# A change to a kernel

A Trainium2 kernel in Tile. Each change is traced through the code before it is run; then its result is given, and at the end why.

## The inputs

From the reference program:

~~~python
kernel_name = 'mk_adaln_d1_jaxref_r4_e2a5cf'
~~~

The reference program's inputs, by name, type and shape:

~~~text
L0_attn_hidden_states: float32 [4, 1024, 256]
L0_attn_Wq: float32 [1024, 256]
L0_attn_Wk: float32 [1024, 256]
L0_attn_Wv: float32 [1024, 256]
L0_attn_Wa: float32 [16, 256]
L0_attn_ba: float32 [16]
L0_attn_Wb: float32 [16, 256]
L0_attn_bb: float32 [16]
L0_attn_conv_q_w: float32 [1024, 1, 4]
L0_attn_conv_q_b: float32 [1024]
L0_attn_conv_k_w: float32 [1024, 1, 4]
L0_attn_conv_k_b: float32 [1024]
L0_attn_conv_v_w: float32 [1024, 1, 4]
L0_attn_conv_v_b: float32 [1024]
L0_attn_Wg: float32 [1024, 256]
L0_attn_bg: float32 [1024]
L0_attn_Wo: float32 [256, 1024]
L0_ffn_router_w: float32 [8, 256]
L0_ffn_w1: float32 [8, 512, 256]
L0_ffn_b1: float32 [8, 512]
L0_ffn_w2: float32 [8, 256, 512]
L0_ffn_b2: float32 [8, 256]
L0_c: float32 [4, 256]
L0_wmod: float32 [256, 1536]
~~~

## The kernel

This version passes the check below. Parts that the changes do not touch are left out, as marked.

~~~python
import heapq
from contextlib import ExitStack
import concourse.bass as bass
import concourse.tile as tile
from concourse import mybir
from concourse._compat import with_exitstack
F32 = mybir.dt.float32
I32 = mybir.dt.int32
U32 = mybir.dt.uint32
AF = mybir.ActivationFunctionType
ALU = mybir.AluOpType
AX = mybir.AxisListType
PSUM = bass.MemoryType.PSUM
B, D, C, NH, DH, KC = 4, 256, 1024, 16, 64, 4
HP = NH // 2
TC, TH, TE = 32, 16, 8
TP = 2 * TC
BL = 256
NE, NF = 8, 512
P = 128
CLIP = 5.0
SAFE = 4.99
SILU_MIN = -0.28
LN_EPS = 1e-5
NORM_EPS = 1e-12
GATE_MIN = 0.25
_C = {}
# ... lines 28 to 33 left out
C_COLS = _at
C_SHORT = P + NE
def by_batch(outside, rows):
    for h in range(2):
        for b in range(B):
            n, m = (h * B + b) * TH, (b * 2 + h) * TH
            yield outside[n : n + TH], rows[m : m + TH]
def modulation(tc, a, modt, run, modc=None):
    nc = tc.nc
    first = 6 - modt.shape[1]
    CA, GA, CB, GB = 1 - first, 2 - first, 4 - first, 5 - first
    n = P // (B * run)
    with tc.tile_pool(name="m_sb", bufs=1) as mp, tc.tile_pool(
        name="m_ps", bufs=2, space=PSUM
    ) as mps:
        wmod = mp.tile([P, 2, 6 * D], F32, name="wmod")
        nc.scalar.dma_start(wmod, a["wmod"])
        cT = mp.tile([P, 2, B], F32, name="cT")
        nc.sync.dma_start(cT, a["cT"])
        scT = mp.tile([P, 2, B], F32, name="scT")
        nc.scalar.activation(scT, cT, AF.Silu)
        scB = mp.tile([P, 2, n, B, run], F32, name="scB")
# ... lines 56 to 61 left out
        if modc is not None:
            ps = mps.tile([P, 2, 2, B], F32, name="ps_modc")
# ... lines 64 to 75 left out
        for g in range(first // 2, 3):
            ps = mps.tile([P, 512], F32, name="ps_mod")
# ... lines 78 to 88 left out
        for m in (GA, GB):
            sgn = mp.tile([P, D], F32, name=f"sgn{m}")
            nc.vector.tensor_scalar(sgn, modt[:, m], 0.0, 2.0, ALU.is_ge, ALU.mult)
            mag = mp.tile([P, D], F32, name=f"mag{m}")
# ... lines 93 to 98 left out
def layernorm(nc, modt, eps):
    def norm_mod(pool, x, shift, scale, name, eng=None):
        eng = eng or nc.vector
        st = pool.tile([P, 6], F32, name=f"{name}_st")
        nc.vector.bn_stats(st, x)
        mv = pool.tile([P, 2], F32, name=f"{name}_mv")
        nc.vector.bn_aggr(mv, st)
        rs = pool.tile([P, 1], F32, name=f"{name}_rs")
        nc.scalar.activation(rs, mv[:, 1:2], AF.Sqrt, bias=eps)
        nc.vector.reciprocal(rs, rs)
        h = pool.tile([P, D], F32, name=f"{name}_h")
# ... lines 110 to 115 left out
def adaln_block(ctx: ExitStack, tc: tile.TileContext, a: dict, out: bass.AP):
    nc = tc.nc
    nch = a["x"].shape[0]
    x1_dram = nc.dram_tensor("x1_scratch", [nch, P, D], F32, kind="Internal").ap()
    cst = ctx.enter_context(tc.tile_pool(name="cst", bufs=1))
    consts = cst.tile([P, C_SHORT], F32, name="consts")
    nc.sync.dma_start(consts, a["consts"][:, :C_SHORT])
    con = {k: consts[:, lo:hi] for k, (lo, hi) in _C.items() if hi <= C_SHORT}
    ones = cst.tile([P, P], F32, name="ones")
    nc.vector.memset(ones, 1.0)
    eps = cst.tile([P, 1], F32, name="eps")
    nc.vector.memset(eps, LN_EPS)
    modt = cst.tile([P, 4, D], F32, name="modt")
    modc = cst.tile([P, 2, 2, B], F32, name="modc")
    modulation(tc, a, modt, TC, modc)
    norm_mod = layernorm(nc, modt, eps)
    n_safe = cst.tile([1, 1], I32, name="n_safe")
# ... lines 133 to 139 left out
class Routes:
    def __init__(self, nc, pool, nch, con, ones):
        self.room = nch * P + BL
        dram = lambda name, shape: nc.dram_tensor(name, shape, F32, kind="Internal").ap()
# ... lines 144 to 147 left out
        self.of = pool.tile([P, nch, 2], F32, name="of_all")
        self.row = pool.tile([P, nch, 2], F32, name="row_all")
        self.dif = pool.tile([P, nch], F32, name="dif_all")
        self.next = pool.tile([P, NE], F32, name="next")
        nc.vector.tensor_scalar(self.next, con["iota8"], float(self.room), None, ALU.mult)
        self.before = pool.tile([P, P], F32, name="before")
        nc.vector.tensor_tensor_scan(self.before, ones, con["ident"], 0.0, ALU.mult, ALU.add)
        nc.vector.tensor_tensor(self.before, self.before, con["ident"], ALU.subtract)
        self.zero = pool.tile([P, D], F32, name="zero_row")
        nc.gpsimd.memset(self.zero, 0.0)
@with_exitstack
def chunks(ctx, tc, a, nch, con, ones, modt, modc, x1_dram, n_safe, rt):
    nc = tc.nc
    GA, SB, CB = 0, 1, 2
    ident, iota8 = con["ident"], con["iota8"]
    npair = nch // 2
    wp = ctx.enter_context(tc.tile_pool(name="c_w", bufs=1))
    bp = ctx.enter_context(tc.tile_pool(name="c_buf", bufs=1))
    s1 = ctx.enter_context(tc.tile_pool(name="c_one", bufs=1))
    s2 = ctx.enter_context(tc.tile_pool(name="c_two", bufs=2))
    s3 = ctx.enter_context(tc.tile_pool(name="c_thr", bufs=3))
    ps_c = ctx.enter_context(tc.tile_pool(name="c_psc", bufs=3, space=PSUM))
    ps_s = ctx.enter_context(tc.tile_pool(name="c_pss", bufs=1, space=PSUM))
    ps_g = ctx.enter_context(tc.tile_pool(name="c_psg", bufs=3, space=PSUM))
    E = mybir.EngineType
    ctx.enter_context(tc.manual_schedule(engines={E.PE, E.DVE, E.Activation, E.Pool}))
    clock = [0.0, 0]
    put_off = []
    def later(us, what):
        todo = [what]
        def now():
            while todo:
                todo.pop()()
        clock[1] += 1
        heapq.heappush(put_off, (clock[0] + us, clock[1], now))
        return now
    def advance(us):
        clock[0] += us
        while put_off and put_off[0][0] <= clock[0]:
            heapq.heappop(put_off)[2]()
    unread = [None] * 3
    def bank(shape, name):
        read = unread.pop(0)
        unread.append(None)
        if read is not None:
            read()
        return ps_g.tile(shape, F32, name=name, tag="g")
    half_p = lambda p: slice(p * 64, p * 64 + 64)
    quads = [slice(b * 32, b * 32 + 32) for b in range(B)]
    def weight(name, shape, eng):
        t = wp.tile(list(shape), F32, name=f"w_{name}")
        eng.dma_start(t, a[name])
        return t
# ... lines 201 to 204 left out
    w_o = wp.tile([P, HP, D], F32, name="w_o")
    b_gt = wp.tile([P, HP], F32, name="b_gt")
# ... lines 207 to 213 left out
    bias = wp.tile([1, 2, 2, 2, HP], F32, name="bias")
    for par in range(2):
        for s in range(2):
            nc.vector.tensor_copy(bias[:, s, :, par], b_ab[:, s])
    QC, KK, VC = 0, 1, 2
    S = bp.tile([P, B, HP, DH], F32, name="S")
    nc.gpsimd.memset(S, 0.0)
    eye = bp.tile([P, TH * (TC + 1) + 1], F32, name="eye")
# ... lines 222 to 224 left out
    zero = bp.tile([P, TC], F32, name="zero")
    nc.gpsimd.memset(zero, 0.0)
    root = bp.tile([P, TC], F32, name="root")
    nc.gpsimd.memset(root, -0.5)
    T_all = bp.tile([P, 4, TE * (TC + 1)], F32, name="T")
    nc.gpsimd.memset(T_all, 0.0)
    T = T_all.rearrange("p x y -> p (x y)")[:, : TC * TC].rearrange("p (s t) -> p s t", t=TC)
    T_blocks = T_all[:, :, : TE * TC].rearrange("p x (s t) -> p x s t", t=TC)
    T_diag = T_all.rearrange("p x y -> p (x y)")[:, : TC * TC : TC + 1]
    hT = [bp.tile([P, 2, 2, B, KC - 1 + TC], F32, name=f"hT{i}") for i in range(2)]
    nc.gpsimd.memset(hT[0][:, :, 0, :, : KC - 1], 0.0)
    worst = bp.tile([P, nch * 2], F32, name="worst")
    unsafe = bp.tile([P, 1], F32, name="unsafe")
    nc.vector.memset(unsafe, -SAFE)
    carry = bp.tile([P, 2, HP, B], F32, name="carry")
    nc.gpsimd.memset(carry, 0.0)
    def statistics(rows):
        n = len(rows)
        mv = s1.tile([P, n, 2], F32, name="mv", padded_shape=[P, 8, 2])
        for i, x in enumerate(rows):
            st = s1.tile([P, 6], F32, name="st")
            nc.vector.bn_stats(st, x)
            nc.vector.bn_aggr(mv[:, i], st)
        rs = s1.tile([P, n], F32, name="rs", padded_shape=[P, 8])
        nc.vector.tensor_scalar_add(rs, mv[:, :, 1], LN_EPS)
        nc.gpsimd.tensor_tensor(rs, rs, root[:, :n], ALU.pow)
        nm = s1.tile([P, n], F32, name="nm", padded_shape=[P, 8])
        nc.vector.scalar_tensor_tensor(nm, mv[:, :, 0], -1.0, rs, op0=ALU.mult, op1=ALU.mult)
        return lambda i: (rs[:, i : i + 1], nm[:, i : i + 1])
    def normed(x, stat, name):
        h = s2.tile([P, D], F32, name=f"{name}_h")
        nc.scalar.activation(h, x, AF.Identity, scale=stat[0], bias=stat[1])
        return h
    def modulated(h):
        nc.gpsimd.tensor_tensor(h, h, modt[:, CB], ALU.mult)
        nc.gpsimd.tensor_tensor(h, h, modt[:, SB], ALU.add)
        return h
    def route(c, h):
# ... lines 263 to 265 left out
        hT2 = s1.tile([P, 2, P], F32, name="hT2", tag="wA")
# ... lines 267 to 271 left out
        one = s1.tile([P, 2, NE], F32, name="one")
        both = s1.tile([P, NE], F32, name="both")
        def choose():
            lg = s1.tile([P, NE], F32, name="lg")
            nc.vector.tensor_copy(lg, ps_l)
            top = s1.tile([P, NE], F32, name="top")
            idx = s1.tile([P, NE], U32, name="idx")
# ... lines 279 to 295 left out
        def place():
            row = s1.tile([P, NE], F32, name="row")
# ... lines 298 to 301 left out
            at = s2.tile([P, 2], U32, name="at")
            nc.vector.tensor_copy(at, rt.row[:, c])
            def send():
                for k in range(2):
                    nc.gpsimd.indirect_dma_start(
                        out=rt.rows,
                        out_offset=bass.IndirectOffsetOnAxis(ap=at[:, k : k + 1], axis=0),
                        in_=h,
                        in_offset=None,
                    )
            later(3.0, send)
        placed = unread[-1] = later(1.0, place)
        yield
        placed()
    def routing(chunks, hs):
        for (c, _), h in zip(chunks, hs):
            yield from route(c, h)
    x_of = {}
    def load_x(c):
        x_of[c] = s3.tile([P, D], F32, name="x", bufs=9)
        for there, here in by_batch(a["x"][c], x_of[c]):
            nc.sync.dma_start(here, there)
    def load_kq(hp):
        w = s3.tile([P, 2, 2, P], F32, name="w_kq")
        for x, i in ((KK, 0), (QC, 1)):
            nc.sync.dma_start(w[:, :, i], a["w_qkv"][:, :, x, hp])
        return w
    def load_v(hp):
        w = s3.tile([P, 2, P], F32, name="w_v", bufs=2)
        nc.sync.dma_start(w, a["w_qkv"][:, :, VC, hp])
        wg = s3.tile([P, 2, P], F32, name="w_gt", bufs=2)
        for p in range(2):
            nc.sync.dma_start(wg[:, :, half_p(p)], a["w_g"][:, :, p, hp * DH : (hp + 1) * DH])
        return w, wg
    w_next = []
    def pre(g, r, after, new, before):
        h_t = hT[g % 2]
        yield next(before, 0)
        xs = []
# ... lines 341 to 355 left out
        for par in range(2):
            for dc in range(2):
                for b, q in enumerate(quads):
                    nc.tensor.matmul(
                        ps[q, :, :, par],
                        lhsT=h_t[:, dc, par, b, KC - 1 :],
                        rhs=w_ab[:, dc],
                        start=False,
# ... lines 364 to 366 left out
        ab_r = s1.tile([P, 2, 32], F32, name="ab_r")
# ... lines 368 to 372 left out
        kq = s2.tile([P, 2, HP, 2, B, TC], F32, name="kq")
        v = s2.tile([P, HP, 2, B, TC], F32, name="v")
        gate = s2.tile([P, HP, 2, B, TC], F32, name="gate")
        r["v"], r["gate"] = v, gate
        def project(w, x, hp, o):
            ps = bank([P, 2 * B, KC - 1 + TC], "ps_q")
            for dc in range(2):
                nc.tensor.matmul(
                    ps.rearrange("p y t -> p (y t)"),
                    lhsT=w[:, dc],
                    rhs=h_t[:, dc].rearrange("p x b t -> p (x b t)"),
                    start=(dc == 0),
                    stop=(dc == 1),
# ... lines 386 to 397 left out
        def silu(f):
            f = f.rearrange("p h x b t -> p (h x b t)")
            smooth.append(later(2.5, lambda: nc.scalar.activation(f, f, AF.Silu)))
# ... lines 401 to 426 left out
        def keys_and_queries():
            for hp in range(HP):
                w = w_next.pop(0)
                w_next.append(load_kq((hp + 2) % HP))
                for x, i in ((KK, 0), (QC, 1)):
                    project(w[:, :, i], x, hp, kq[:, i, hp])
                    if hp % 2:
                        silu(kq[:, i, hp - 1 : hp + 1])
                    yield 1.5
# ... lines 436 to 439 left out
        ab = s1.tile([P, 2, TC], F32, name="ab")
        nc.vector.transpose(ab.rearrange("p s t -> p (s t)"), ab_r.rearrange("p s n -> p (s n)"))
        al, be = ab[:, 0], ab[:, 1]
        arep = s1.tile([P, TC, TC], F32, name="arep")
# ... lines 444 to 448 left out
        gam = s1.tile([P, TC, TC], F32, name="gam")
# ... lines 450 to 460 left out
        dec = s1.tile([P, 32, TC], F32, name="dec", tag="arep")
# ... lines 462 to 476 left out
        kk_r = s1.tile([P, 32, TC], F32, name="kk_r")
        dq = s2.tile([P, 32, TC], F32, name="dq")
        by_p = lambda z: z.rearrange("q (p x h) t -> q p x h t", p=2, x=2)
        for par in range(2):
            for p in range(2):
                ps = bank([P, HP, 2, TC], "ps_kk")
                for hp in range(HP):
                    for b, q in enumerate(quads):
                        nc.tensor.matmul(
                            ps[q, hp],
                            lhsT=kq[half_p(p), 0, hp, par, b],
                            rhs=kq[half_p(p), :, hp, par, b],
                            start=True,
                            stop=True,
                        )
                nc.scalar.copy(by_p(kk_r)[:, p, par], ps[:, :, 0])
                nc.vector.tensor_tensor(
                    by_p(dq)[:, p, par], ps[:, :, 1], by_p(dec)[:, p, par], ALU.mult
                )
                yield 0.7
                yield next(rest)
        kk = s1.tile([P, TC, TC], F32, name="kk")
        nc.vector.transpose(kk, kk_r.rearrange("p n t -> p t n"))
        rk = s1.tile([P, TC], F32, name="rk")
        nc.vector.tensor_scalar_max(rk, diag(kk), NORM_EPS**2)
        nc.scalar.activation(rk, rk, AF.Sqrt)
        blocks = lambda z: [z[:, x * TH : (x + 1) * TH, x * TH : (x + 1) * TH] for x in range(2)]
        A_all = s1.tile([P, 2, TH * TH + TH], F32, name="A")
        A = A_all[:, :, : TH * TH].rearrange("p x (t s) -> p x t s", t=TH)
# ... lines 506 to 508 left out
        for x in range(2):
            nc.vector.tensor_tensor(
                A[:, x], blocks(gam)[x].rearrange("p s t -> p t s"), blocks(kk)[x], ALU.mult
            )
        kd = s1.tile([P, 32, TC], F32, name="kd", tag="gam")
        nc.gpsimd.tensor_tensor(kd, dec, kk_r, ALU.mult)
        yield 3.0
        yield next(rest)
        kend = [s3.tile([P, HP, 2, DH], F32, name="kend") for _ in range(2)]
        kmax = s1.tile([P, 32], F32, name="kmax")
        def rows_of_k(par, x):
            hs = slice(4 * x, 4 * x + 4)
            ps = bank([P, 4, 2, DH], "ps_kt")
            for i in range(4):
                nc.tensor.transpose(
                    ps[:, i].rearrange("q p j -> q (p j)"),
                    kq[:, 0, 4 * x + i, par].rearrange("q b t -> q (b t)"),
                    ident,
                )
            pick = lambda z: z.rearrange("q (p x h) -> q x h p", p=2, x=2)[:, par, hs]
            nc.vector.tensor_reduce(pick(kmax), ps, AX.X, ALU.max)
            nc.vector.tensor_tensor(
                kend[par][:, hs],
                ps,
                pick(dec[:, :, TC - 1]).unsqueeze(3).to_broadcast([P, 4, 2, DH]),
                ALU.mult,
            )
# ... lines 536 to 538 left out
        spread = s2.tile([P, 3, TC], F32, name="spread")
        nc.vector.tensor_tensor_scan(spread[:, 1], al, zero, 1.0, ALU.mult, ALU.add)
        nc.vector.scalar_tensor_tensor(
            spread[:, 0], spread[:, 1], -1.0, rk, op0=ALU.mult, op1=ALU.mult
        )
        nc.vector.tensor_copy(spread[:, 2], al)
        for b, q in enumerate(quads):
            nc.sync.dma_start(
                g_dram[g][:3, :, b].rearrange("w n t -> n w t"), spread[q]
            )
        w_t = s1.tile([P, TC], F32, name="w_t")
        nc.vector.tensor_tensor(w_t, be, rk, ALU.mult)
        wr = s1.tile([P, TC], F32, name="wr")
        nc.vector.tensor_tensor(wr, w_t, rk, ALU.mult)
        nc.vector.tensor_copy(T_diag, w_t)
        wA = s1.tile([P, 4, TE, TE], F32, name="wA")
# ... lines 555 to 566 left out
        def scaled(w):
            for par in range(2):
                sc = s1.tile([P, HP, B, TC], F32, name="sc", tag=("kk", "kk_r")[par])
                for p in range(2):
                    nc.sync.dma_start(
                        sc[half_p(p)].rearrange("q h b t -> q (h b t)"),
                        at_heads(g, w, p, par).partition_broadcast(DH),
                    )
                for h4 in range(0, HP, 4):
                    o = kq[:, w, h4 : h4 + 4, par]
                    nc.gpsimd.tensor_tensor(o, o, sc[:, h4 : h4 + 4], ALU.mult)
                if w == 1:
                    last = s3.tile([P, B, HP], F32, name="last")
                    nc.gpsimd.tensor_copy(last.rearrange("q b h -> q h b"), sc[:, :, :, TC - 1])
                    r["last"].append(last)
        for t in range(1, TE):
            prod = s1.tile([P, 4, t, t], F32, name="prod", padded_shape=[P, 4, TE, 2 * TE])
# ... lines 584 to 591 left out
            if t == 2:
                rows_of_k(1, 0)
                yield 1.4
                scaled(1)
            elif t == 4:
# ... lines 597 to 599 left out
                kmax_l = s1.tile([P, 32], F32, name="kmax_l")
# ... lines 601 to 608 left out
        for x in range(2):
            at = [slice(x * TH + y * TE, x * TH + (y + 1) * TE) for y in range(2)]
            prod = s1.tile([P, TE, TE, TE], F32, name="prod8", tag="prod")
# ... lines 612 to 617 left out
            X = s1.tile([P, TE, TE], F32, name="X")
# ... lines 619 to 625 left out
            prod = s1.tile([P, TE, TE, TE], F32, name="prod8", tag="prod")
# ... lines 627 to 635 left out
        Tt = s2.tile([P, 32, TC], F32, name="Tt")
        nc.vector.transpose(Tt.rearrange("p n t -> p t n"), T.rearrange("p s t -> p t s"))
        yield 2.0 + next(rest, 0)
        Tn = s1.tile([P, 32, TH], F32, name="Tn", tag="A", padded_shape=[P, 34, TH])
        nc.vector.transpose(Tn.rearrange("p n s -> p s n"), T[:, 0:TH])
        r_r = s1.tile([P, 32], F32, name="r_r")
        nc.vector.transpose(r_r, rk)
        Tr = s1.tile([P, 32, TH], F32, name="Tr")
# ... lines 644 to 651 left out
        def below():
            ps = bank([P, 32, TH], "ps_t1")
            for n in range(32):
                for q in quads:
                    nc.tensor.matmul(ps[q, n], lhsT=kd[q, n], rhs=Tn[q, n], start=True, stop=True)
                if n == 15:
                    yield 1.0
            low = s1.tile([P, 32, TH], F32, name="low", tag="prod")
# ... lines 660 to 673 left out
            for q in quads:
                top = slice(q.start, q.start + TH)
                nc.scalar.copy(Tt[top, :, TH:], ps[top])
            yield 1.0
        r["below"] = below()
    def at_heads(g, w, p, par, x=None):
        n, m = (p * 16 + par * 8, 8) if x is None else (p * 16 + par * 8 + 4 * x, 4)
        return g_dram[g][w, n : n + m].rearrange("n b t -> (n b t)")
    def to_channels(g, hs):
        h_t = hT[g % 2]
        if g > 0:
            nc.gpsimd.tensor_copy(h_t[:, :, 0, :, : KC - 1], hT[1 - g % 2][:, :, 1, :, TC:])
        ps = bank([P, 2, 2, B, TC], "ps_h")
        for par, h in enumerate(hs):
# ... lines 688 to 691 left out
        for dc in range(2):
            for b in range(B):
                nc.scalar.activation(
                    h_t[:, dc, :, b, KC - 1 :],
                    ps[:, dc, :, b],
                    AF.Identity,
# ... lines 698 to 700 left out
        later(3.0, lambda: nc.gpsimd.tensor_copy(h_t[:, :, 1, :, : KC - 1], h_t[:, :, 0, :, TC:]))
    def chunk(g, par, r, prev):
        kq, v, Tt, dq, kend = r["kq"], r["v"], r["Tt"], r["dq"], r["kend"][par]
        n_of = lambda p, hp: p * 16 + par * 8 + hp
        if prev:
            outputs(*prev)
        ps_z = [ps_c.tile([P, HP, DH], F32, name="ps_z", tag="c") for _ in range(2)]
        for hp in range(HP):
            for p in range(2):
                for b, q in enumerate(quads):
                    nc.tensor.matmul(
                        ps_z[p][q, hp],
                        lhsT=v[half_p(p), hp, par, b],
                        rhs=ident[half_p(p), half_p(p)],
                        start=(hp == 0),
                        stop=False,
# ... lines 717 to 719 left out
        z = s1.tile([P, 2, HP, DH], F32, name="z", tag="o")
        for hp in range(HP):
            for p in range(2):
                for b, q in enumerate(quads):
                    nc.tensor.matmul(
                        ps_z[p][q, hp],
                        lhsT=kq[half_p(p), 0, hp, par, b],
                        rhs=S[half_p(p), b, hp],
                        start=False,
                        stop=True,
                        skip_group_check=True,
                    )
        for p in range(2):
            nc.scalar.copy(z[:, p], ps_z[p])
        def decayed(b2):
            bs = slice(2 * b2, 2 * b2 + 2)
            aS = s1.tile([P, 2, HP, DH], F32, name="aS")
            nc.gpsimd.tensor_tensor(
                aS.rearrange("q b h i -> q (b h) i"),
                S[:, bs].rearrange("q b h i -> q (b h) i"),
                r["last"][par][:, bs].rearrange("q b h -> q (b h)").unsqueeze(2)
                .to_broadcast([P, 2 * HP, DH]),
                ALU.mult,
            )
            return aS
        aS = [decayed(0)]
        if prev:
            bound(*prev, 0)
        yield 2.3, 0.9
        yield 0.0, None
        u = s2.tile([P, HP, 2, DH], F32, name="u")
        for p in range(2):
            ps = ps_c.tile([P, HP, DH], F32, name="ps_u", tag="c")
            for hp in range(HP):
                for q in quads:
                    nc.tensor.matmul(
                        ps[q, hp], lhsT=Tt[q, n_of(p, hp)], rhs=z[q, p, hp], start=True, stop=True
                    )
            nc.scalar.copy(u[:, :, p], ps)
        if prev:
            finish(*prev)
        yield 4.9, 0.8
        ps_o = [ps_c.tile([P, HP, DH], F32, name="ps_o", tag="c") for _ in range(2)]
        for hp in range(HP):
            for p in range(2):
                for b, q in enumerate(quads):
                    nc.tensor.matmul(
                        ps_o[p][q, hp],
                        lhsT=kq[half_p(p), 1, hp, par, b],
                        rhs=S[half_p(p), b, hp],
                        start=(hp == 0),
                        stop=False,
# ... lines 772 to 774 left out
        def state(b2):
            ps = ps_s.tile([P, 2, HP, DH], F32, name="ps_s")
            for hp in range(HP):
                for i in range(2):
                    for p in range(2):
                        q = quads[2 * b2 + i]
                        nc.tensor.matmul(
                            ps[half_p(p), i, hp],
                            lhsT=kend[q, hp, p],
                            rhs=u[q, hp, p],
                            start=True,
                            stop=True,
                        )
            nc.vector.tensor_tensor(S[:, 2 * b2 : 2 * b2 + 2], ps, aS[b2], ALU.add)
        state(0)
        later(2.0, lambda: aS.append(decayed(1)))
        if prev:
            bound(*prev, 1)
        yield 1.9, 0.8
        o = s1.tile([P, HP, 2, DH], F32, name="o")
        for p in range(2):
            for hp in range(HP):
                for q in quads:
# ... lines 798 to 804 left out
                    )
            nc.scalar.copy(o[:, :, p], ps_o[p])
        yield 1.4, 0.5
        if len(aS) < 2:
            advance(2.0)
        state(1)
        r["left"] = (g, par, r, o, u)
        yield 1.0, 0.9
    def outputs(g, par, r, o, u):
        yT = r["yT"] = s1.tile([P, HP, B, TC], F32, name="yT")
        for x in range(2):
            hs = slice(4 * x, 4 * x + 4)
            ps = bank([P, 4, B, TC], "ps_y")
            for i in range(4):
                nc.tensor.transpose(
                    ps[:, i].rearrange("q b t -> q (b t)"),
                    o[:, 4 * x + i].rearrange("q p i -> q (p i)"),
                    ident,
                )
            nc.vector.tensor_tensor(yT[:, hs], ps, r["gate"][:, hs, par], ALU.mult)
    def finish(g, par, r, o, u):
# ... lines 826 to 835 left out
        add = s1.tile([P, D], F32, name="add", tag="Tr", padded_shape=[P, 2 * D])
        nc.vector.tensor_tensor(add, ps_w, modt[:, GA], ALU.mult)
        def store():
            nc.gpsimd.tensor_tensor(x1, x1, add, ALU.add)
            nc.sync.dma_start(x1_dram[c], x1)
            done.append((c, x1))
        def copy():
            nc.sync.dma_start(
                rt.x1[c].rearrange("(h b t) d -> b h (t d)", h=2, b=B),
                x1_dram[c].rearrange("(b h t) d -> b h (t d)", h=2, b=B),
            )
        later(1.5, store)
        later(12.0, copy)
    def bound(g, par, r, o, u, x):
        for step in bounding:
            step()
        hs = slice(4 * x, 4 * x + 4)
        aR, kR = over_i = [s1.tile([P, 4, B, TC], F32, name=name) for name in ("aR", "kR")]
        for z, w in zip(over_i, (2, 3)):
            for p in range(2):
                nc.sync.dma_start(
                    z[half_p(p)].rearrange("q h b t -> q (h b t)"),
                    at_heads(g, w, p, par, x).partition_broadcast(DH),
                )
        ps = bank([P, 4, P], "ps_ut")
        for i in range(4):
            nc.tensor.transpose(ps[:, i], u[:, 4 * x + i].rearrange("q p i -> q (p i)"), ident)
        sides = s1.tile([P, 2, 4, P], F32, name="sides")
        for y, sign in enumerate((1.0, -1.0)):
            nc.scalar.activation(sides[:, y], ps, AF.Relu, scale=sign)
        least = s1.tile([P, 4, P], F32, name="least")
        nc.scalar.mul(least, ps, -SILU_MIN)
        by_t = sides.rearrange("q y h (b t) -> q y h b t", t=TC)
        def moves():
            a0 = s2.tile([P, 4, B], F32, name="a0")
            nc.gpsimd.tensor_copy(a0, aR[:, :, :, 0])
            nc.gpsimd.memset(aR[:, :, :, 0], 0.0)
            c0 = s2.tile([P, 2, 4, B], F32, name="c0")
            nc.gpsimd.tensor_tensor(
                c0, carry[:, :, hs], a0.unsqueeze(1).to_broadcast([P, 2, 4, B]), ALU.mult
            )
            for y in range(2):
                grow = sides[:, y]
                nc.gpsimd.tensor_tensor(grow, grow, kR.rearrange("q h b t -> q h (b t)"), ALU.mult)
                nc.gpsimd.tensor_tensor(grow, grow, least, (ALU.subtract, ALU.add)[y])
                nc.gpsimd.tensor_tensor(by_t[:, y, :, :, 0], by_t[:, y, :, :, 0], c0[:, y], ALU.add)
        def over(y):
            f = sides[:, y].rearrange("q h r -> q (h r)")
            nc.vector.tensor_tensor_scan(
                f, aR.rearrange("q h b t -> q (h b t)"), f, 0.0, ALU.mult, ALU.add
            )
        def most():
            nc.scalar.copy(carry[:, :, hs], by_t[:, :, :, :, TC - 1])
            f = sides.rearrange("q y h r -> q (y h r)")
            at = (2 * g + par) * 2 + x
            nc.scalar.activation(f, f, AF.Relu, bias=unsafe, accum_out=worst[:, at : at + 1])
        bounding[:] = [
            later(2.0, moves),
            later(9.0, lambda: over(0)),
            later(11.0, lambda: over(1)),
            later(15.0, most),
        ]
    bounding = []
    g_dram = nc.dram_tensor("g_scratch", [npair, 4, 32, B, TC], F32, kind="Internal").ap()
    rows = rt.rows.rearrange("(e n p) d -> n p e d", e=NE, p=P)
    blank = iter(range(nch + BL // P))
    def clear(count):
        for _, n in zip(range(count), blank):
            nc.sync.dma_start(rows[n], rt.zero.unsqueeze(1).to_broadcast([P, NE, D]))
    done = []
# ... lines 906 to 916 left out
    PRE_US = 88.0
    prev = None
    for g in range(npair):
        for c in range(2 * g + 4, min(2 * g + 6, nch)):
            load_x(c)
        newer = {} if g + 2 < npair else None
        after, done = done, []
# ... lines 924 to 927 left out
        for par in range(2):
            for us, share in chunk(g, par, now, prev):
                advance(0.5 * us)
                if share is None:
# ... lines 932 to 935 left out
                while spent < due:
# ... lines 937 to 942 left out
                    advance(0.8 * us)
            prev = now["left"]
            clear(1 + par)
        for us in parts:
# ... lines 947 to 954 left out
    after = after + done
# ... lines 956 to 961 left out
    ok = s1.tile([P, 2], F32, name="ok")
    ext = s1.tile([P, 2], F32, name="ext")
    nc.vector.tensor_reduce(ext[:, 0:1], worst, AX.X, ALU.add)
    nul = s2.tile([P, B * HP * DH], F32, name="nul", tag="gate")
# ... lines 966 to 969 left out
    ps = ps_g.tile([1, 1], F32, name="ps_ok", tag="g")
# ... lines 971 to 973 left out
def steps(ctx, tc, a, nch, ones, eps, x1_dram):
    nc = tc.nc
    SA, CA, GA = 0, 1, 2
    wp = ctx.enter_context(tc.tile_pool(name="a_w", bufs=1))
    scon = wp.tile([P, C_COLS], F32, name="scon")
# ... lines 979 to 981 left out
    modt = wp.tile([P, 6, D], F32, name="modn")
# ... lines 983 to 985 left out
    bp = ctx.enter_context(tc.tile_pool(name="a_buf", bufs=1))
    sp = ctx.enter_context(tc.tile_pool(name="a_tmp", bufs=1))
    rp = ctx.enter_context(tc.tile_pool(name="a_ring", bufs=2))
    ps_d = ctx.enter_context(tc.tile_pool(name="a_psd", bufs=2, space=PSUM))
    ps_p = ctx.enter_context(tc.tile_pool(name="a_psp", bufs=2, space=PSUM))
    ps_y = ctx.enter_context(tc.tile_pool(name="a_psy", bufs=1, space=PSUM))
    ps_k = ctx.enter_context(tc.tile_pool(name="a_psk", bufs=1, space=PSUM))
    ps_m = ctx.enter_context(tc.tile_pool(name="a_psm", bufs=2, space=PSUM))
    def weight(name, shape, eng):
        t = wp.tile(list(shape), F32, name=f"w_{name}")
        eng.dma_start(t, a[name])
        return t
    x_sb = [bp.tile([P, D], F32, name=f"x_sb{i}") for i in range(1)]
# ... lines 999 to 1008 left out
    S = [bp.tile([P, HP, DH], F32, name=f"S{b}") for b in range(B)]
    aS = [bp.tile([P, HP, DH], F32, name=f"aS{b}") for b in range(B)]
    ext = bp.tile([P, 3, HP, B, KC - 1 + TC], F32, name="ext")
    kq = [bp.tile([P, TH + half, P], F32, name=f"kq{half}") for half in range(2)]
    kz = [bp.tile([P, TH, P], F32, name=f"kz{half}") for half in range(2)]
    abc = [bp.tile([P, HP, B, TC], F32, name=f"abc{i}") for i in range(1)]
    v2 = [bp.tile([P, 2, HP, DH], F32, name=f"v2_{i}") for i in range(1)]
    hT = [bp.tile([P, 2, 2, B * TH], F32, name=f"hT{i}") for i in range(1)]
# ... lines 1017 to 1022 left out
    def pre(i):
        h = norm_mod(sp, x_sb[i], SA, CA, "ln1")
        ps_h = ps_m.tile([P, 2, 2, B, TH], F32, name="ps_h", tag="m")
# ... lines 1026 to 1029 left out
        hbt = sp.tile([P, 2, B, TC], F32, name="hbt")
# ... lines 1031 to 1034 left out
        ps_s = ps_m.tile([P, 2 * NH], F32, name="ps_s", tag="m")
# ... lines 1036 to 1038 left out
        ab = sp.tile([P, 2, NH], F32, name="ab")
        nc.scalar.activation(ab.rearrange("p s h -> p (s h)"), ps_s, AF.Sigmoid)
        ps_v = ps_m.tile([P, 2, HP], F32, name="ps_bv", tag="m")
# ... lines 1042 to 1049 left out
        beta_r = sp.tile([P, 2, HP], F32, name="beta_r")
        nc.scalar.activation(beta_r, ps_v, AF.Sigmoid)
        nc.vector.tensor_copy(ext[:, :, :, :, : KC - 1], ext[:, :, :, :, TC:])
        act = sp.tile([P, 3, HP, B, TC], F32, name="act")
        for hp in range(HP):
            ps_q = ps_m.tile([P, 3, B, TC], F32, name="ps_q", tag="m")
# ... lines 1056 to 1081 left out
        vn = sp.tile([P, HP, 2, B, TH], F32, name="vn")
# ... lines 1083 to 1086 left out
        k2 = sp.tile([P, HP, B * TC], F32, name="k2", tag="k2")
# ... lines 1088 to 1090 left out
        ps_n = ps_m.tile([P, HP, 2], F32, name="ps_n", tag="m")
        for hp in range(HP):
            nc.tensor.matmul(ps_n[:, hp], lhsT=k2[:, hp], rhs=bones, start=True, stop=True)
        scl = sp.tile([P, 3, NH], F32, name="scl")
        nrm = sp.tile([P, NH], F32, name="nrm")
# ... lines 1096 to 1103 left out
        ps_t = ps_m.tile([NH, 3, P], F32, name="ps_t", tag="m")
        for s in range(3):
            nc.tensor.transpose(ps_t[:, s], scl[:, s], ident)
        sclT = sp.tile([NH, 3, P], F32, name="sclT")
        nc.scalar.copy(sclT, ps_t)
        ks = sp.tile([P, HP, B, TC], F32, name="ks", tag="k2")
        kn = sp.tile([P, HP, B, TC], F32, name="kn")
        for hp in range(HP):
            ps_b = ps_m.tile([P, 3, P], F32, name="ps_b", tag="m")
# ... lines 1113 to 1144 left out
        for half in range(2):
            ps_r = ps_m.tile([P, HP, DH], F32, name="ps_r", tag="m")
# ... lines 1147 to 1159 left out
    def gate_out(i, half, y):
        ps_g = ps_k.tile([P, HP * DH], F32, name="ps_g", tag="k")
# ... lines 1162 to 1172 left out
        g = sp.tile([P, HP * DH], F32, name="g")
        nc.scalar.activation(g, ps_g, AF.Silu)
        yg = sp.tile([P, HP * DH], F32, name="yg")
        nc.vector.tensor_tensor(yg, y, g, ALU.mult)
        ps_c = ps_k.tile([P, HP // 2, 2, 64], F32, name="ps_c", tag="k")
# ... lines 1178 to 1182 left out
    def post(i, x1_to, ygT):
        ps_o = ps_m.tile([P, D], F32, name="ps_o", tag="m")
# ... lines 1185 to 1193 left out
        x1 = sp.tile([P, D], F32, name="x1")
# ... lines 1195 to 1200 left out
    def scan(i):
        ygT = sp.tile([P, HP // 2, 2, 2, 64], F32, name="ygT")
        y = None
        for s in range(TC + 1):
# ... lines 1205 to 1207 left out
            if s % 4 == 0 and not last:
                kdT = ps_k.tile([P, 4, P], F32, name="kdT", tag="k")
                for x in range(4):
                    nc.tensor.transpose(kdT[:, x], kz[half][:, t + x], ident)
                kd = rp.tile([P, 4, P], F32, name="kd", bufs=3)
                nc.scalar.copy(kd, kdT)
            pp = [ps_p.tile([P, HP * DH], F32, name="pp") for _ in range(2)]
            u = rp.tile([P, HP * DH], F32, name="u")
# ... lines 1216 to 1243 left out
            if not last:
                for b in range(B):
                    dd = ps_d.tile([P, HP, DH], F32, name="dd")
# ... lines 1247 to 1255 left out
            if s > 0:
                ty = (s - 1) % TH
                if ty == 0:
                    y = ps_y.tile([P, HP * DH], F32, name="y")
# ... lines 1260 to 1276 left out
def blocks(ctx, tc, a, nch, con, modt, rt, out):
    nc = tc.nc
    GB = 3
    ident, iota8 = con["ident"], con["iota8"]
    NS = BL // P
    NB = rt.nb
    NJ = nch * P // BL
    OVER = 1.0 / BL
    kp = ctx.enter_context(tc.tile_pool(name="b_keep", bufs=1))
    wp = ctx.enter_context(tc.tile_pool(name="b_w", bufs=3))
    sp = ctx.enter_context(tc.tile_pool(name="b_sb", bufs=2))
    cp = ctx.enter_context(tc.tile_pool(name="b_co", bufs=4))
    ps_t = ctx.enter_context(tc.tile_pool(name="b_pst", bufs=2, space=PSUM))
    ps_h = ctx.enter_context(tc.tile_pool(name="b_psh", bufs=4, space=PSUM))
    ps_y = ctx.enter_context(tc.tile_pool(name="b_psy", bufs=2, space=PSUM))
    def small(name, *shape):
        return kp.tile([P, *shape], F32, name=name)
# ... lines 1294 to 1303 left out
    over = small("over", NE, NJ)
# ... lines 1305 to 1341 left out
    table = kp.tile([1, NB, 2], I32, name="table")
    nc.vector.tensor_copy(table[:, :, 0], of[0:1])
    nc.vector.tensor_copy(table[:, :, 1], row[0:1])
    mine = kp.tile([P, 2 * nch, NE], F32, name="mine")
# ... lines 1346 to 1354 left out
    atf = kp.tile([P, 2 * nch], F32, name="atf")
    nc.vector.tensor_reduce(atf, mine, AX.X, ALU.add)
    nc.vector.tensor_tensor(atf, rt.row.rearrange("p c k -> p (c k)"), atf, ALU.subtract)
    at_b = kp.tile([P, nch, 2], U32, name="at_b")
    nc.vector.tensor_copy(at_b.rearrange("p c k -> p (c k)"), atf)
    at = kp.tile([P, nch, 2], U32, name="at_out")
    dif = kp.tile([P, nch], F32, name="dif_out")
    gate = kp.tile([P, D], F32, name="gate_out")
    for to, src in ((at, at_b), (dif, rt.dif), (gate, modt[:, GB])):
        for there, here in by_batch(to, src):
            nc.scalar.dma_start(there, here)
    SP = [mybir.EngineType.SP]
    for i in range(NB):
        e = nc.values_load(table[:, i, 0:1], engines=SP, min_val=0, max_val=NE - 1)
        r0 = nc.values_load(table[:, i, 1:2], engines=SP, min_val=0, max_val=NE * rt.room - BL)
        hb = wp.tile([P, NS, D], F32, name="hb")
        nc.sync.dma_start(hb, rt.rows[bass.ds(r0, BL)].rearrange("(s p) d -> p s d", p=P))
        w1 = wp.tile([P, 2, NF], F32, name="w1")
        nc.sync.dma_start(w1, a["w1"][bass.ds(e, 1)].rearrange("o p c f -> (o p) c f"))
        w2 = wp.tile([P, 4, D], F32, name="w2")
        nc.sync.dma_start(w2, a["w2"][bass.ds(e, 1)].rearrange("o p c f -> (o p) c f"))
        b1 = wp.tile([P, 4], F32, name="b1")
        nc.sync.dma_start(b1, a["b1"][:, bass.ds(e, 1)].rearrange("p o c -> p (o c)"))
        b2 = wp.tile([P, D], F32, name="b2")
# ... lines 1379 to 1381 left out
        ps = ps_t.tile([P, 2, NS, P], F32, name="ps_t")
# ... lines 1383 to 1385 left out
        hT = sp.tile([P, 2, BL], F32, name="hT")
        nc.vector.tensor_copy(hT.rearrange("p c n -> p (c n)"), ps.rearrange("p c s n -> p (c s n)"))
        hm = sp.tile([P, 4, BL], F32, name="hm")
        for fc in range(4):
            ps = ps_h.tile([P, BL], F32, name="ps_hm")
# ... lines 1391 to 1399 left out
        yb = sp.tile([P, NS, D], F32, name="yb", bufs=3)
        for s in range(NS):
            ps = ps_y.tile([P, D], F32, name="ps_yb")
# ... lines 1403 to 1409 left out
    prob = kp.tile([P, 2, nch], F32, name="prob")
    for k, sign in enumerate((1.0, -1.0)):
        nc.scalar.activation(prob[:, k], dif, AF.Sigmoid, scale=sign)
    for c in range(nch):
        x1 = cp.tile([P, D], F32, name="x1o")
        nc.sync.dma_start(x1, rt.x1[c])
        y = []
        for k in range(2):
            y.append(cp.tile([P, D], F32, name=f"y{k}"))
# ... lines 1419 to 1432 left out
def experts(ctx, tc, a, nch, con, norm_mod, modt, x1_dram, out):
    nc = tc.nc
    SB, CB, GB = 1, 2, 3
    ident, iota8 = con["ident"], con["iota8"]
    nsub = min(4, nch)
    wp = ctx.enter_context(tc.tile_pool(name="e_w", bufs=1))
    sp = ctx.enter_context(tc.tile_pool(name="e_sb", bufs=2))
    ps_h = ctx.enter_context(tc.tile_pool(name="e_psh", bufs=3, space=PSUM))
    ps_y = ctx.enter_context(tc.tile_pool(name="e_psy", bufs=3, space=PSUM))
    ps_m = ctx.enter_context(tc.tile_pool(name="e_psm", bufs=2, space=PSUM))
    rw = wp.tile([P, 2, NE], F32, name="rw")
    nc.sync.dma_start(rw, a["router"])
    b1 = wp.tile([P, NE, 4], F32, name="b1")
    nc.sync.dma_start(b1, a["b1"])
    b2 = wp.tile([NE, D], F32, name="b2")
    nc.sync.dma_start(b2, a["b2"])
    w1, w2 = [], []
    for e in range(NE):
        w1.append(wp.tile([P, 2, NF], F32, name=f"w1_{e}"))
        nc.scalar.dma_start(w1[e], a["w1"][e])
        w2.append(wp.tile([P, 4, D], F32, name=f"w2_{e}"))
        nc.scalar.dma_start(w2[e], a["w2"][e])
    for g in range(nch // nsub):
        x1 = sp.tile([P, nsub, D], F32, name="x1e", bufs=3)
        nc.sync.dma_start(x1, x1_dram[g * nsub : (g + 1) * nsub].rearrange("c p d -> p c d"))
        h2T = sp.tile([P, 2, nsub, P], F32, name="h2T")
        comb = sp.tile([P, nsub, NE], F32, name="comb")
        combT = sp.tile([NE, nsub, P], F32, name="combT")
        acc = sp.tile([P, nsub, D], F32, name="acc")
        for c in range(nsub):
            h = norm_mod(sp, x1[:, c], SB, CB, "ln2")
            ps_t = ps_m.tile([P, 2, P], F32, name="ps_t2", tag="m")
# ... lines 1465 to 1467 left out
            ps_l = ps_m.tile([P, NE], F32, name="ps_l", tag="m")
# ... lines 1469 to 1472 left out
            lg = sp.tile([P, NE], F32, name="lg")
            nc.vector.tensor_copy(lg, ps_l)
            top = sp.tile([P, NE], F32, name="top")
            idx = sp.tile([P, NE], U32, name="idx")
            nc.vector.max_with_indices(top, idx, lg)
            idf = sp.tile([P, 2], F32, name="idf")
            nc.vector.tensor_copy(idf, idx[:, 0:2])
            dif = sp.tile([P, 2], F32, name="dif")
            nc.vector.tensor_tensor(dif[:, 0:1], top[:, 0:1], top[:, 1:2], ALU.subtract)
            nc.vector.tensor_tensor(dif[:, 1:2], top[:, 1:2], top[:, 0:1], ALU.subtract)
            prob = sp.tile([P, 2], F32, name="prob")
            nc.scalar.activation(prob, dif, AF.Sigmoid)
            one = sp.tile([P, 2, NE], F32, name="one")
# ... lines 1486 to 1491 left out
            ps_ct = ps_m.tile([NE, P], F32, name="ps_ct", tag="m")
            nc.tensor.transpose(ps_ct, comb[:, c], ident)
            nc.vector.tensor_copy(combT[:, c], ps_ct)
            ps_b = ps_m.tile([P, D], F32, name="ps_b2", tag="m")
            nc.tensor.matmul(ps_b, lhsT=combT[:, c], rhs=b2, start=True, stop=True)
            nc.vector.tensor_copy(acc[:, c], ps_b)
        for e in range(NE):
            hm = sp.tile([P, 4, nsub, P], F32, name="hm")
            for fc in range(4):
                ps = ps_h.tile([P, nsub * P], F32, name="ps_hm")
# ... lines 1502 to 1512 left out
            for c in range(nsub):
                ps = ps_y.tile([P, D], F32, name="ps_ye")
# ... lines 1515 to 1553 left out
    def g(name):
        return np.asarray(i[name])
    def rows(w):
        return w.reshape(2, P, -1).transpose(1, 0, 2)
# ... lines 1558 to 1593 left out
def kernel(**inputs):
# ... lines 1595 to 1598 left out
    aps = {
        k: nc.dram_tensor(f"in_{k}", v.shape, mybir.dt.from_np(v.dtype), kind="ExternalInput").ap()
# ... lines 1601 to 1603 left out
    out = nc.dram_tensor("out_0", (nch, P, D), F32, kind="ExternalOutput").ap()
# ... lines 1605 to 1610 left out
~~~

## The check

Each version is built for the chip and then run in the instruction-level simulator with its race detector on. The run must end, and the outputs must be finite and agree with the reference within bounds. A version can fail by a data race, a semaphore race, a deadlock, NaN or inf, wrong values, a read of memory that it has not written, or a refusal by the build. The simulator fills memory that was never written with NaN and refuses most reads of bytes that still belong to an earlier tile. Tile gives a tile its slot at its first write; tiles of one tag take their slots in the order in which the code first writes them, while other ready work may be reordered; a deadlock over slots is found when the kernel is built.

## Change 1, to the kernel above

~~~diff
--- before.py
+++ after.py
@@ -336,6 +336,8 @@
     w_next = []
     def pre(g, r, after, new, before):
         h_t = hT[g % 2]
+        for copy in halo:
+            copy()
         yield next(before, 0)
         xs = []
         if new is not None:
@@ -510,8 +512,6 @@
             nc.vector.tensor_tensor(
                 A[:, x], blocks(gam)[x].rearrange("p s t -> p t s"), blocks(kk)[x], ALU.mult
             )
-        kd = s1.tile([P, 32, TC], F32, name="kd", tag="gam")
-        nc.gpsimd.tensor_tensor(kd, dec, kk_r, ALU.mult)
         yield 3.0
         yield next(rest)
         kend = [s3.tile([P, HP, 2, DH], F32, name="kend") for _ in range(2)]
@@ -592,6 +592,8 @@
             if t == 2:
                 rows_of_k(1, 0)
                 yield 1.4
+                kd = s1.tile([P, 32, TC], F32, name="kd", tag="gam")
+                nc.gpsimd.tensor_tensor(kd, dec, kk_r, ALU.mult)
                 scaled(1)
             elif t == 4:
                 rows_of_k(1, 1)
@@ -698,7 +700,10 @@
                     scale=modc[:, dc, 1, b : b + 1],
                     bias=modc[:, dc, 0, b : b + 1],
                 )
-        later(3.0, lambda: nc.gpsimd.tensor_copy(h_t[:, :, 1, :, : KC - 1], h_t[:, :, 0, :, TC:]))
+        halo[:] = [
+            later(6.0, lambda: nc.gpsimd.tensor_copy(h_t[:, :, 1, :, : KC - 1], h_t[:, :, 0, :, TC:]))
+        ]
+    halo = []
     def chunk(g, par, r, prev):
         kq, v, Tt, dq, kend = r["kq"], r["v"], r["Tt"], r["dq"], r["kend"][par]
         n_of = lambda p, hp: p * 16 + par * 8 + hp
@@ -788,8 +793,6 @@
             nc.vector.tensor_tensor(S[:, 2 * b2 : 2 * b2 + 2], ps, aS[b2], ALU.add)
         state(0)
         later(2.0, lambda: aS.append(decayed(1)))
-        if prev:
-            bound(*prev, 1)
         yield 1.9, 0.8
         o = s1.tile([P, HP, 2, DH], F32, name="o")
         for p in range(2):
@@ -808,6 +811,8 @@
         if len(aS) < 2:
             advance(2.0)
         state(1)
+        if prev:
+            bound(*prev, 1)
         r["left"] = (g, par, r, o, u)
         yield 1.0, 0.9
     def outputs(g, par, r, o, u):
@@ -844,19 +849,20 @@
                 rt.x1[c].rearrange("(h b t) d -> b h (t d)", h=2, b=B),
                 x1_dram[c].rearrange("(b h t) d -> b h (t d)", h=2, b=B),
             )
-        later(1.5, store)
+        later(4.0, store)
         later(12.0, copy)
     def bound(g, par, r, o, u, x):
         for step in bounding:
             step()
         hs = slice(4 * x, 4 * x + 4)
         aR, kR = over_i = [s1.tile([P, 4, B, TC], F32, name=name) for name in ("aR", "kR")]
-        for z, w in zip(over_i, (2, 3)):
-            for p in range(2):
-                nc.sync.dma_start(
-                    z[half_p(p)].rearrange("q h b t -> q (h b t)"),
-                    at_heads(g, w, p, par, x).partition_broadcast(DH),
-                )
+        def spread():
+            for z, w in zip(over_i, (2, 3)):
+                for p in range(2):
+                    nc.sync.dma_start(
+                        z[half_p(p)].rearrange("q h b t -> q (h b t)"),
+                        at_heads(g, w, p, par, x).partition_broadcast(DH),
+                    )
         ps = bank([P, 4, P], "ps_ut")
         for i in range(4):
             nc.tensor.transpose(ps[:, i], u[:, 4 * x + i].rearrange("q p i -> q (p i)"), ident)
@@ -890,10 +896,11 @@
             at = (2 * g + par) * 2 + x
             nc.scalar.activation(f, f, AF.Relu, bias=unsafe, accum_out=worst[:, at : at + 1])
         bounding[:] = [
-            later(2.0, moves),
-            later(9.0, lambda: over(0)),
-            later(11.0, lambda: over(1)),
-            later(15.0, most),
+            later(1.0, spread),
+            later(4.5, moves),
+            later(12.0, lambda: over(0)),
+            later(14.0, lambda: over(1)),
+            later(19.0, most),
         ]
     bounding = []
     g_dram = nc.dram_tensor("g_scratch", [npair, 4, 32, B, TC], F32, kind="Internal").ap()
~~~

### Trace

1. The hunks, in order.
 - `pre` start: runs every entry of `halo` before `yield next(before, 0)`. It touches `hT[...][:, :, 1, :, : KC - 1]`.
 - `kd` removed after `A`. It touches pool `s1`, tag "gam", and reads `dec` (tag "arep") and `kk_r`.
 - `kd` added at `t == 2`, after `rows_of_k(1, 0)` and a yield, before `scaled(1)`.
 - `to_channels`: the Pool halo copy goes from `later(3.0)` to `later(6.0)` and is kept in `halo`; `halo = []` follows.
 - `chunk`: `bound(*prev, 1)` moves from after `state(0)` to after `state(1)`.
 - `finish`: `store` goes from 1.5 to 4.0 (tile `add`, tag "Tr", and `x1`, `x1_dram`, `done`).
 - `bound`: the DMAs into `aR`, `kR` become `spread`, run later.
 - `bounding`: five steps at 1.0, 4.5, 12, 14 and 19.

2. Is `halo` bound when used? It is a local of `chunks`, set between two nested definitions and changed only by `halo[:] =`. `pre` is a generator, so its body runs only when the driver starts it, after the definitions. Each entry is a `now` with `while todo: todo.pop()()`, so a forced copy cannot run a second time from the heap.

3. Can projection read a halo not yet written? `project` reads all of `h_t[:, dc]`, including columns 0 to 2 of par 1. The a/b matmuls read only `KC - 1 :`. For g = 0, `nc.gpsimd.memset(hT[0][:, :, 0, :, : KC - 1], 0.0)` covers par 0, and the copy covers par 1. If `to_channels(g)` precedes the start of `pre(g)`, the loop forces the copy before any projection. The call sites are left out, so that premise is unseen. `pre` computes work for `new`, a later pair, which fits the call coming earlier. The next pair's `to_channels` reads `hT[1 - g % 2][:, :, 1, :, TC:]`, data columns that the delayed copy does not write.

4. Who may overwrite `kd`'s inputs before its new place? `dec` must survive for `rows_of_k(1, 0)` and `rows_of_k(1, 1)`, which read `dec[:, :, TC - 1]`; the second is at t = 4, after `kd`. `kk_r` is the sharper case: `scaled` creates `sc` with `tag=("kk", "kk_r")[par]`, so par 1 takes its slot. `kd`'s multiply is written before `scaled(1)` and on Pool, so the DMA into `sc` waits for its read. `scaled` is not defined before that region. Lines 536 to 538, 555 to 566 and 584 to 591 are partly unseen; no printed line takes "kk_r" there.

5. Does "gam" still rotate correctly with one slot? `gam` is last read in print by the `A` multiplies, x = 0 and 1. `kd` is written later than before, so its write still follows them. Its printed reader is `below`, `lhsT=kd[q, n]`, whose generator is made after the t loop. T goes 1 to 7, so t = 2 is always met once, and the closure finds `kd` bound. For the next pair, `gam` follows the previous `below` as far as `before` drives it, which the diff leaves alone. Operands are SBUF float32, legal on Pool.

6. Does the t = 2 order close a cycle? On Pool: `kd`, then the multiplies by `sc`. The `sc` par 1 DMA waits for `kd`; `kd` waits for DVE's `dec` and ACT's `kk_r`, both issued long before. No edge points back.

7. Does moving `bound(*prev, 1)` outlive `u`? `u` is in `s2`, two slots. Chunk n writes its own `u` into the second slot while the previous one is held. The third `u` is written in chunk n + 1, after chunk n's `bound(*prev, 1)` has issued the transposes. First chunk: `prev` is None, no bound. Middle: the previous `u` gets halves 0 and 1 within one chunk. `o` shares its tag with `z`, but `bound` never reads `o`; `outputs(*prev)` reads it at the chunk start.

8. Can delayed bound steps mix the tiles of two calls? `aR`, `kR`, `sides` and `least` have one slot each. Every `bound` begins with `for step in bounding: step()`, and the order is spread, moves, over 0, over 1, most. So half 1's steps, if still pending when the next chunk calls half 0, all issue before the new `sides` write. Unforced, the times 1.0 < 4.5 < 12 < 14 < 19 keep that order. `aR` gets its first write in `spread`, before `moves` reads it, and both halves of partitions are covered by `p in range(2)`. The inner name `spread` does not meet the tile `spread` of `pre`.

9. Are DRAM sources stable for the late DMAs? `g_dram[g]` has its own region per pair; w = 2 is `spread[:, 2]` of `pre(g)`, w = 3 is stored in an omitted part. No later pair writes that region. The Trainium skill requires a DMA reader of an earlier DMA's bytes to wait on its completion semaphore; Tile tracks the write and the read and adds that wait.

10. Is `carry` still in order? `moves` for half x reads `carry[:, :, hs]`, which `most` for the same half wrote a chunk earlier. Both halves pass through forced `bounding`, so that earlier `most` is issued first.

11. Does `store` at 4.0 leave `add` unread when its slot is wanted? After `finish`, `yield 4.9, 0.8` gives `advance(2.45)`. At 1.5 the store ran inside it; at 4.0 pieces of `pre` can issue first, about 1.55 of clock. The danger is `Tr`, same tag "Tr", first written in that window: its writer would wait for a Pool add issued later, and a Pool writer would deadlock. `Tr` comes after the whole T inverse, near the end of `pre`. The shares sum to 4.8 a chunk (0.5 + 0.9 + 0.8 + 0.4 + 0.8 + 0.5 + 0.9), so the second `finish` stands at 6.2 of 9.6, about 65 percent of the pass. If `due` scales PRE_US = 88 by them, the window opens near 57 and is over soon. The first `finish` is at about 15 percent. `Tr` plausibly falls much later, though the driver lines are left out. Two stores cannot overlap: a chunk between them advances well over 4.0.

12. Are the tails flushed? `copy` at 12.0 stays after `store`, so `x1_dram` is written first. `worst` needs the last `most`, now 19 instead of 15, and `after + done` needs the last store at 4.0. The closing lines are omitted; a flush by a large advance or by forcing serves both, while a fixed advance between 15 and 19 would leave a column of `worst` unwritten. Nothing printed shows such a number.

13. Does PSUM traffic change? `bound` takes one `bank` and reads it at once by ACT (two Relus and a mul). The moved call shifts the three-slot "g" rotation in code order, and `bank` still calls the pending `read` of the slot reused. `state(1)` uses `ps_s`, a separate pool, so no cycle appears.

14. Forecast: no certain fault is found on any printed path. The riskiest new access is the delayed read of `add` against `Tr`, followed by `kd`'s late read of `kk_r`, which `kd` standing before `scaled(1)` closes. The remaining doubt is the omitted driver and tail timing. A pass is expected.

Verdict before the run: it passes the check (chance of passing: 80 in 100).

### Result

The version passed the check.

## Why change 1 passed

A near version read memory that it had not written, or went out of bounds:

~~~text
RuntimeError: Attempt to read data for sbuf tensor hT0_186 (id: 38) accessed memory that's partially uninitialized
~~~

From that version to this one:

~~~diff
--- before.py
+++ after.py
@@ -337,4 +337,6 @@
     def pre(g, r, after, new, before):
         h_t = hT[g % 2]
+        for copy in halo:
+            copy()
         yield next(before, 0)
         xs = []
@@ -699,5 +701,8 @@
                     bias=modc[:, dc, 0, b : b + 1],
                 )
-        later(6.0, lambda: nc.gpsimd.tensor_copy(h_t[:, :, 1, :, : KC - 1], h_t[:, :, 0, :, TC:]))
+        halo[:] = [
+            later(6.0, lambda: nc.gpsimd.tensor_copy(h_t[:, :, 1, :, : KC - 1], h_t[:, :, 0, :, TC:]))
+        ]
+    halo = []
     def chunk(g, par, r, prev):
         kq, v, Tt, dq, kend = r["kq"], r["v"], r["Tt"], r["dq"], r["kend"][par]
~~~

The fragile place is the halo of the first pair. `project` multiplies by `h_t[:, dc].rearrange("p x b t -> p (x b t)")`, so it reads columns 0 to 2 of both halves. For g = 0 the memset `hT[0][:, :, 0, :, : KC - 1]` covers only half 0. Half 1 gets those columns solely from the Pool copy registered by `later`.

`later` emits an instruction only when `advance` reaches its time or when the returned function is called. The near version delayed the copy to 6.0 and nothing forced it. Its message names `hT0_186` as "partially uninitialized", which fits a read with half 0 complete and three columns of half 1 still missing. The reader is likely the `project` matmul; the message names no instruction.

The only lines that differ are the `halo` list and the loop `for copy in halo: copy()` at the start of `pre`. With them the copy is issued before any projection, whatever the clock says, and Tile then sees write before read. `todo.pop()` keeps the heap from issuing it twice. The rule comes from the code: Tile orders accesses as written, so a delayed writer must be called before its reader. For the second pair, `hT[1]` has no older half 1 halo either, so a copy issued after its projection would leave unwritten columns again; from the third pair on it would leave old halo values.

On a chip. No chip run of this version is shown, and a pass in the simulator leaves that open.

The trace in hindsight. The forecast was right, and step 3 decided it: it asked about this halo and closed it with the forcing loop. Step 14, however, ranks `add` against `Tr` as riskiest, while the near run broke at the halo that step 3 had already closed. Step 3 rested on the unseen call order of `to_channels` and `pre`, step 4 on omitted users of "kk_r", step 6 on the unprinted engine that writes `dec`, step 11 on a guess about the driver's pacing, and step 12 on the omitted tail. The pass settles these for the simulated schedule: no missing halo, slot deadlock or unwritten `worst` column arose.

To carry over. When a deferred write is given a longer delay, find the first instruction that reads its bytes and check that a call, rather than the clock alone, emits the write before it, starting with the first iteration where no older data exists.
